# A change to a kernel

A Trainium2 kernel in raw Bass. Each change is traced through the code before it is run; then its result is given, and at the end why.

## The inputs

The reference program's inputs, by name, type and shape:

~~~text
x: float32 [4, 512, 128]
ctx_1024: float32 [4, 32, 128]
L0_attn_gate_w: float32 [128, 1, 7]
L0_attn_gate_b: float32 [128]
L0_attn_cand_w: float32 [128, 1, 7]
L0_attn_cand_b: float32 [128]
L0_attn_log_decay: float32 [128]
L0_attn_out_w: float32 [128, 128]
L0_attn_out_b: float32 [128]
L0_attn_norm_w: float32 [128]
L0_xattn_ln1_g: float32 [128]
L0_xattn_ln1_b: float32 [128]
L0_xattn_ln2_g: float32 [128]
L0_xattn_ln2_b: float32 [128]
L0_xattn_Wq: float32 [128, 1024]
L0_xattn_Wkv: float32 [128, 2048]
L0_xattn_Wo: float32 [1024, 128]
L0_ffn_Wq: float32 [128, 128]
L0_ffn_bq: float32 [128]
L0_ffn_Wk: float32 [128, 128]
L0_ffn_bk: float32 [128]
L0_ffn_Wv: float32 [128, 128]
L0_ffn_bv: float32 [128]
L0_ffn_Wo: float32 [128, 128]
L0_ffn_bo: float32 [128]
L0_ffn_router_w: float32 [128, 1]
L0_ffn_router_b: float32 [1]
L0_ffn_W1: float32 [4, 128, 512]
L0_ffn_b1: float32 [4, 512]
L0_ffn_W2: float32 [4, 512, 128]
L0_ffn_b2: float32 [4, 128]
L0_ffn_ln1_g: float32 [128]
L0_ffn_ln1_b: float32 [128]
L0_ffn_ln2_g: float32 [128]
L0_ffn_ln2_b: float32 [128]
L1_attn_norm1_w: float32 [128]
L1_attn_norm2_w: float32 [128]
L1_attn_conv_w: float32 [128, 4]
L1_attn_conv_b: float32 [128]
L1_attn_wq: float32 [128, 128]
L1_attn_wk: float32 [128, 128]
L1_attn_wv: float32 [128, 128]
L1_attn_wb: float32 [128, 16]
L1_attn_wa: float32 [128, 16]
L1_attn_wo: float32 [128, 128]
L1_attn_wg: float32 [128, 345]
L1_attn_wu: float32 [128, 345]
L1_attn_wd: float32 [345, 128]
L1_xattn_Wq: float32 [128, 128]
L1_xattn_bq: float32 [128]
L1_xattn_Wk: float32 [128, 128]
L1_xattn_bk: float32 [128]
L1_xattn_Wv: float32 [128, 128]
L1_xattn_bv: float32 [128]
L1_xattn_Wo: float32 [128, 128]
L1_xattn_bo: float32 [128]
L1_ffn_ln1_w: float32 [128]
L1_ffn_ln2_w: float32 [128]
L1_ffn_wqkv: float32 [192, 128]
L1_ffn_wo: float32 [128, 128]
L1_ffn_gate_w: float32 [8, 128]
L1_ffn_w13: float32 [8, 512, 128]
L1_ffn_w2: float32 [8, 128, 256]
~~~

## The kernel

This version passes the check below. Parts that the changes do not touch are left out, as marked.

~~~python
from contextlib import ExitStack
import numpy as np
import concourse.bass as bass
from concourse import mybir
ALU = mybir.AluOpType
ACT = mybir.ActivationFunctionType
AX = mybir.AxisListType
F32 = mybir.dt.float32
I32 = mybir.dt.int32
BF16 = mybir.dt.bfloat16
B, T, D = 4, 512, 128
H, HD = 16, 8
XH, XD = 16, 64
S = 32
KEYS = T + S
QB = T // 128
# ... lines 17 to 29 left out
OUT_LAG = 8
# ... lines 31 to 57 left out
def program(nc, xT, ctxT, vecs, groups, out, stages=6):
    ctx = ExitStack()
    with ctx:
# ... lines 61 to 63 left out
        def sem(name):
            if name not in sem_of:
                sem_of[name] = ctx.enter_context(nc.semaphore(name))
            return sem_of[name]
        vec = sb("vec", NVEC)
        x_cur = sb("x_cur", B * T).rearrange("p (b t) -> p b t", b=B)
        x_aux = sb("x_aux", B * T).rearrange("p (b t) -> p b t", b=B)
        cent = sb("cent", B * T).rearrange("p (b t) -> p b t", b=B)
# ... lines 72 to 78 left out
        place = {"wB": reg1, "wD": reg1, "wM0": reg2, "wM1": reg2}
# ... lines 80 to 82 left out
        wt = {}
# ... lines 84 to 90 left out
        arena = sb("arena", arena_cols)
        ps = ctx.enter_context(nc.psum_tensor("ps", [128, 8, 512], F32))
        def v(name, i=0, n=1):
            c = VEC[name][0] + i
            return vec[:, c:c + n]
        class Carve:
            def __init__(self):
                self.at = 0
            def __call__(self, cols):
                a = arena[:, self.at:self.at + cols]
                self.at += cols
                assert self.at <= arena_cols, self.at
                return a
        ident, ones = wt["ident"], wt["ones"]
        class Norm:
# ... lines 106 to 124 left out
                e.matmul(ps[:, slot, 0:w], wt["centre"], src, start=True, stop=True).then_inc(sem("norm_mean"), 1)
# ... lines 126 to 140 left out
            def act_root(self, e, n):
                _, _, w, slot = self.chunks[n]
# ... lines 143 to 146 left out
            def dve_square(self, e, n):
                c = self.centred(n)
                _, _, w, slot = self.chunks[n]
# ... lines 150 to 157 left out
            def dve_scale(self, e, n):
                dst, c = self.chunks[n][1], self.centred(n)
# ... lines 160 to 179 left out
            def done(self, n):
                return sem("norm_done"), self.first + n + 1
        counts = {x: 0 for x in ("mean", "act", "sq")}
        def make_norm(*a, **k):
            n = Norm(*a, **k)
            N, A = len(n.chunks), len(n.on_act)
            n.first_mean, n.before = counts["mean"], n.first
            n.first_act, n.first_sq = counts["act"], counts["sq"]
            counts["mean"] += N if n.mean else 0
            counts["act"] += A
            counts["sq"] += N - A
            return n
# ... lines 192 to 223 left out
        def add_norms(*norms):
            items = [(n, b) for n in norms for b in range(len(n.chunks))]
            for n in norms[1:]:
                n.before = norms[0].first
            pe_steps.append(norm_pe(items))
            act_steps.append(norm_act(items))
            dve_steps.append(norm_dve(items))
        def batches(src, dst):
            return [(src[:, b, :], dst[:, b, :], T, b) for b in range(B)]
        def counted(name, base=0, step=1):
            return [(sem(name), base + step * (b + 1)) for b in range(B)]
        pe_steps, act_steps, dve_steps, pool_steps, sp_steps = [], [], [], [], []
        final = None
# ... lines 237 to 244 left out
        P = TAPS // 2
# ... lines 246 to 262 left out
        n_ctx = make_norm([(ctx_in[:, :], ctx_ln[:, :], B * S, 3)], [(sem("load_ctx"), 16)], gain="x_ln1_g",
                          bias="x_ln1_b", other_table=True)
        def b1_dve(e):
# ... lines 266 to 270 left out
            for n, (acc, w, b0) in enumerate(((cand, "cand_w", 0), (gate, "gate_w", PB))):
                for k in range(TAPS):
                    src = x_pad[:, b0:, k:k + T]
# ... lines 274 to 336 left out
        if stages >= 2:
# ... lines 338 to 372 left out
            f_normed, f_squared, f_rooted = sem("f_normed"), sem("f_squared"), sem("f_rooted")
# ... lines 374 to 404 left out
            at7 = {u: n_ + 1 for n_, u in enumerate(uses7)}
            assert len(at7) == len(uses7) == 3 * XP + B + 8 * B
            qk_before = {u: n_ for n_, u in enumerate([u for u in uses7 if u[0] in ("q", "k", "m", "s", "fq", "fk")])}
# ... lines 408 to 416 left out
            def b2_pe(e):
                def free7(use):
                    if at7[use] > 1:
                        e.wait_ge(sem("bank7_read"), at7[use] - 1)
# ... lines 421 to 425 left out
                             start=True, stop=True).then_inc(sem("bank7_written"), 1)
                def early(use):
                    kind, b = use
                    free7(use)
                    if kind == "m":
                        e.wait_ge(sem("bank7_read"), at7["out", b])
                        lhs, rhs = wt["centre"], x_aux[:, b, :]
                    elif kind == "s":
                        e.wait_ge(f_squared, b + 1)
                        lhs, rhs = ones, f_dev
                    else:
                        e.wait_ge(sem("load_wC"), 16)
                        e.wait_ge(f_normed, b + 1)
                        lhs, rhs = wt["f_Wq" if kind == "fq" else "f_Wk"], x_cur[:, b, :]
                    e.matmul(ps[:, 7, :], lhs, rhs, start=True, stop=True).then_inc(sem("bank7_written"), 1)
# ... lines 441 to 448 left out
                    e.wait_ge(sem("bank7_read"), at7["k", n])
# ... lines 450 to 578 left out
            def b2_act(e):
# ... lines 580 to 585 left out
                def exp(P, r):
# ... lines 587 to 589 left out
                    at_ = 2 * P % 4 + r
                    e.activation(prob_of(P, r).rearrange("p (a k) -> p a k", a=2), score_banks(r), ACT.Exp,
                                 bias=x_neg[:, at_:at_ + 1], accum_out=x_sums[:, at_:at_ + 1]).then_inc(sem("exp_done"), 1)
# ... lines 593 to 614 left out
                        f_root(e, early_at(i - 1)[1], sem("bank7_written"), qk_before[early_at(i - 1)] + 1,
                               sem("bank7_read"), at7[early_at(i - 1)])
# ... lines 617 to 622 left out
            def b2_dve(e):
# ... lines 624 to 631 left out
                def normalise(P):
                    at_ = 2 * P % 4
# ... lines 634 to 639 left out
                    e.wait_ge(sem("bank7_written"), qk_before["q", n] + 1)
                    if n >= 2:
                        e.wait_ge(sem("scored"), (n - 1) * 8)
                    e.tensor_scalar(x_qq[:, n % 2, :], ps[:, 7, :], 0.125, None, ALU.mult).then_inc(sem("bank7_read"), 1)
                def k_read(n):
                    e.wait_ge(sem("bank7_written"), qk_before["k", n] + 1)
                    for r in range(2):
                        i = e.tensor_copy(x_kt[64 * r:64 * r + 64, n % 2, MAIN[r]:MAIN[r] + T], ps[64 * r:64 * r + 64, 7, :])
                    i.then_inc(sem("bank7_read"), 1)
                def pv_read(g):
# ... lines 650 to 652 left out
                    e.tensor_copy(ot_of(g % 8), ps[:, 7, :]).then_inc(sem("bank7_read"), 1)
# ... lines 654 to 658 left out
                def total(b):
                    e.wait_ge(sem("b2_out"), b + 1)
                    e.tensor_tensor(x_aux[:, b, :], ps[:, 7, :], x_cur[:, b, :], ALU.add).then_inc(sem("bank7_read"), 1)
                def early_read(i):
                    if i % 4 == 3 and early_at(i - 2) and early_at(i - 2)[0] == "s":
                        f_scale(e, early_at(i - 2)[1])
                    for use in ([early_at(i - 1)] if i % 4 == 2 else [early_at(i)] if i % 4 == 3 else []):
                        if not use:
                            continue
                        kind, b = use
                        count = qk_before[use] + 1
                        if kind == "m":
                            e.wait_ge(sem("pv_done"), 24)
                            f_square(e, b, sem("bank7_written"), count, sem("bank7_read"), at7[use])
                        elif kind == "fq":
                            e.wait_ge(sem("bank7_written"), count)
                            e.tensor_scalar(f_scr[:, 0, :], ps[:, 7, :], v("f_bq"), HD ** -0.5, ALU.add,
                                            ALU.mult).then_inc(sem("bank7_read"), 1)
                        elif kind == "fk":
                            e.wait_ge(sem("bank7_written"), count)
                            e.tensor_scalar(f_scr[:, 2, :], ps[:, 7, :], v("f_bk"), None,
                                            ALU.add).then_inc(sem("bank7_read"), 1)
# ... lines 681 to 712 left out
            def b2_pool(e):
                e.wait_ge(*b1_done)
                for n in range(XP):
# ... lines 716 to 719 left out
                    for r in range(2):
                        at_ = T * (1 - r)
                        i = e.tensor_copy(x_kt[64 * r:64 * r + 64, n % 2, at_:at_ + S],
# ... lines 723 to 730 left out
            act_steps.append(b2_act)
            dve_steps.append(b2_dve)
# ... lines 733 to 739 stand in the diff
            S1, S2 = 3, 2
            ROWS = 9 * HD
            NQ = 4 if rope else 2
            RAW_AT = LAG + PV_AT + 13
            STEPS = 16 * NG + RAW_AT - 4
            QUARTER = 4 * T // 2
            def tile(x):
                return x.bitcast(BF16).rearrange("p (h t) -> p h t", h=4)
            if early is not None:
                at_ = lambda a, n: arena[:, a:a + n]
                quarters = [[at_(14592 + QUARTER * n, QUARTER) for n in range(4)]
                            + [at_(22784 + QUARTER * n, QUARTER) for n in range(2)]
                            + [reg2[:, 4096 + QUARTER * n:4096 + QUARTER * (n + 1)] for n in range(2)],
                            [at_(QUARTER * n, QUARTER) for n in range(8)]]
                p_t, vv, parts, comb = at_(8192, 8 * T), at_(18688, 8 * T), at_(12288, 3 * T), at_(13824, T)
                turned, m_sb, m_pad, m_rest = at_(25856, 2 * T), at_(26880, T), at_(27392, 48), at_(27440, 16)
# ... lines 756 to 765 stand in the diff
            q_pack, k_pack = packs
            p_t = p_t.rearrange("p (s t) -> p s t", s=8)
            vv = vv.rearrange("p (a k h n) -> p a k h n", a=2, k=4, h=H)
            parts, parts_0 = (x.bitcast(BF16).rearrange("p (w i t) -> p w i t", w=2, i=3) for x in (parts, parts_0))
            turned = turned.rearrange("p (a c r) -> p a c r", a=2, r=32)
            comb = comb.rearrange("p (c r) -> p c r", r=32)
            m_rest = m_rest.rearrange("p (h q) -> p h q", h=4)
            m_pad = m_pad.bitcast(BF16).rearrange("p (a q i h) -> p a q i h", a=2, q=4, i=3)
            m_sb = m_sb.bitcast(BF16).rearrange("p (a t) -> p a t", a=2)[0:12]
            ident_bf = wt_bf[:, 0:128]
            ones_row = p_t[0:3, 7, 0:T // 2].bitcast(BF16)
# ... lines 777 to 780 left out
            (score, max_done, score2, exp_done, m_split, m_rows, part_done, written, b7_read, split_q, split_k,
             parts_out) = (
                sem(f"{tag}_{x}") for x in ("score", "max", "score2", "exp", "m_split", "m_rows", "part", "written",
                                            "b7_read", "split_q", "split_k", "parts_out"))
            m_turned, m_copied, raw_turned, rs_done, comb_done, ot_done, qk_ready = (
                sem(f"narrow_{x}") for x in ("m_turned", "m_copied", "raw_turned", "rs_done", "comb", "ot", "qk_ready"))
            groups_0, batches_0 = nth * NG, nth * B
            ready_0 = -2 if early is not None else 2 * batches_0 - 2
            packed = [sem(f"packed{hg}") for hg in range(4)]
# ... lines 790 to 811 left out
            at7 = {u: n_ + 1 for n_, u in enumerate(uses)}
            def keys(u):
# ... lines 814 to 827 stand in the diff
                hg, h, q = G % 4, u // 4, u % 4
                if u == 0:
# ... lines 830 to 832 left out
                pack = (G // 4) % 2
                i = e.matmul(ps[:, step % S1, 0:keys(u)], q_pack[pack][hg][0:ROWS, h, q * 128:q * 128 + 128],
                             k_pack[pack][hg][0:ROWS, h, 0:keys(u)], start=True, stop=not causal,
# ... lines 836 to 856 left out
            def pe(e):
                e.wait_ge(sem("load_" + load), 16)
                def pv(n_):
# ... lines 860 to 862 left out
                    if p == 0:
                        e.wait_ge(b7_read, at7["v", b, 0])
# ... lines 865 to 867 left out
                    for j in range(4):
                        i = e.matmul(ps[32 * j:32 * j + 32, 5, q0:T], vv[:, b % 2, p, G % 4 * 4 + j, :],
                                     p_t[:, n_ % 2 * 4 + j, q0:T], start=(p == 0), stop=(p == 3),
                                     skip_group_check=True)
                    i.then_inc(part_done, 1)
                def out(b):
# ... lines 874 to 881 stand in the diff
                        score_step(e, step)
                    extra = EXTRA.get(step)
                    if extra and extra[0] == "m":
                        e.wait_ge(*b2_done)
                        e.wait_ge(b7_read, at7[extra] - 1)
                        e.matmul(ps[:, 7, :], wt["centre"], x_aux[:, B - 1, :], start=True, stop=True).then_inc(written, 1)
                    if extra and extra[0] == "s":
# ... lines 889 to 894 stand in the diff
                        hg, h, k = G2 % 4, u % 4, u // 4
                        if u == 0:
                            e.wait_ge(m_rows, 16 * (G2 + 1))
                            if G2 == 0:
                                e.wait_ge(ones_rows, 128 * (nth + 1))
                        if m >= S2:
                            e.wait_ge(exp_done, m - S2 + 1)
                        elif early is not None:
                            e.wait_ge(b7_read, at7["qk", 1, NQ - 1])
                        pack = (G2 // 4) % 2
# ... lines 905 to 918 left out
                    if v_of(step) and v_of(step)[0] == "v":
                        b = v_of(step)[1]
                        if early is not None and b == 0:
                            e.wait_ge(*b2_done)
                        e.wait_ge(b7_read, at7["v", b, 0] - 1)
                        for k in range(4):
                            i = e.matmul(ps[:, 7, k * 128:k * 128 + 128], src[:, b, k * 128:k * 128 + 128], wt[wv],
                                         start=True, stop=True)
                        i.then_inc(written, 1)
                    g, r = raw_group(step)
                    if r == 5 and g >= 0 and g % 4 == 3 and g < NG - 1:
# ... lines 930 to 941 stand in the diff
                        e.wait_ge(m_turned, groups_0 + G)
                        if G >= 3:
                            e.wait_ge(m_rows, 16 * (G - 2))
                        e.copy(m_sb[:, (G - 1) % 2, :], ps[0:12, 6, :]).then_inc(m_copied, 1)
                    if u == 8 and 1 <= G <= NG:
# ... lines 947 to 949 left out
                        e.dma_start(q_pack[(G - 1) // 4 % 2][(G - 1) % 4][ROWS:ROWS + 3, :, :],
                                    m_sb[:, (G - 1) % 2, :]).then_inc(m_rows, 16)
                    m = step - LAG
                    if 0 <= m < 16 * NG:
# ... lines 954 to 957 left out
                        e.activation(p_t[:, m % 8, q0:T], ps[:, S1 + m % S2, q0:T], ACT.Exp).then_inc(exp_done, 1)
            def split(e, b, which):
                for step in range(4):
                    for w in which:
                        s_, base = (split_q, split_k)[w], 4 * b
                        scr_, part = (split_scr, scr_1, dev, dev)[b], (parts if b else parts_0)[:, w, :, :]
                        x, rest = scr_[:, 2 * w, :], scr_[:, 2 * w + 1, :]
                        if step == 0:
                            if early is not None and b == 0:
                                e.wait_ge(*f_written[("fq", "fk")[w]])
                            else:
                                e.wait_ge(qk_ready, ready_0 + 2 * b + w + 1)
                            if b:
                                e.wait_ge(parts_out, 16 * 8 * b)
                            i = e.tensor_copy(part[:, 0, :], x)
                        else:
                            e.wait_ge(s_, base + step)
                            if step == 1:
                                i = e.tensor_tensor(rest, x, part[:, 0, :], ALU.subtract)
                            elif step == 2:
                                i = e.tensor_copy(part[:, 1, :], rest)
                            else:
                                i = e.tensor_tensor(part[:, 2, :], rest, part[:, 1, :], ALU.subtract)
                        i.then_inc(s_, 1)
            def qk_read(e, b, j):
                to = scr_1 if b == 1 else dev
                e.wait_ge(written, at7["qk", b, j])
                if b and j == 0:
                    e.wait_ge(split_q, 4 * b)
                    e.wait_ge(split_k, 4 * b)
                bank = ps[:, bank_of(b, j), :]
                if rope:
                    e.scalar_tensor_tensor(out=to[:, j, :], in0=bank, scalar=SC if j < 2 else 1.0,
                                           in1=wt["sin" if j % 2 else "cos"], op0=ALU.mult,
                                           op1=ALU.mult).then_inc(b7_read, 1)
                    if j % 2:
                        e.wait_ge(b7_read, at7["qk", b, j])
                        e.tensor_tensor(to[:, j - 1, :], to[:, j - 1, :], to[:, j, :],
                                        ALU.add).then_inc(qk_ready, 1)
                else:
                    if j == 0:
                        i = e.tensor_scalar(to[:, 0, :], bank, v("f_bq"), SC, ALU.add, ALU.mult)
                    else:
                        i = e.tensor_scalar(to[:, 2, :], bank, v("f_bk"), None, ALU.add)
                    i.then_inc(b7_read, 1)
                    e.wait_ge(b7_read, at7["qk", b, j])
                    e.nop().then_inc(qk_ready, 1)
# ... lines 1005 to 1011 left out
            def dve(e):
                def total(b):
                    e.wait_ge(written, at7["out", b, 0])
                    if bias_v:
                        o = e.scalar_tensor_tensor(out=dst[:, b, :], in0=ps[:, 7, :], scalar=v("f_bo"),
                                                   in1=x_cur[:, b, :], op0=ALU.add, op1=ALU.add)
                    else:
                        o = e.tensor_tensor(dst[:, b, :], ps[:, 7, :], x_cur[:, b, :], ALU.add)
                    o.then_inc(b7_read, 1)
                def turn_back(b):
                    e.wait_ge(comb_done, groups_0 + 4 * (b + 1))
# ... lines 1023 to 1032 stand in the diff
                    if use[0] == "m":
                        f_square(e, B - 1, written, at7[use], b7_read, at7[use])
                    if use[0] == "s":
# ... lines 1036 to 1041 stand in the diff
                            e.wait_ge(part_done, 4 * g + 4)
                            if g >= 2:
                                e.wait_ge(comb_done, groups_0 + g - 1)
                            e.transpose(turned[:, g % 2].rearrange("p c r -> p (c r)"),
                                        ps[:, 5, :]).then_inc(raw_turned, 1)
                        if r == 1:
# ... lines 1048 to 1050 left out
                            e.reciprocal(rs, turned[:, g % 2, :, HD]).then_inc(rs_done, 1)
# ... lines 1052 to 1058 left out
                    if use and use[0] == "v":
                        b = use[1]
                        e.wait_ge(written, at7["v", b, 0])
                        e.wait_ge(vv_set, 3 * (nth + 1))
# ... lines 1063 to 1066 left out
                        if bias_v:
                            bias = wt[bias_v].rearrange("p (h d) -> p h d", h=H).unsqueeze(1).to_broadcast(
                                [128, 4, H, HD])
                            e.tensor_tensor(out_v, in_v, bias, ALU.add).then_inc(b7_read, 1)
                        else:
                            e.tensor_copy(out_v, in_v).then_inc(b7_read, 1)
                turn_back(B - 1)
                total(B - 1)
            def pool(e):
                def split_max(G):
                    base = 4 * G
                    m_t, pad = nm[:, G % 2], m_pad[:, G % 2].rearrange("p q i h -> p i h q")
# ... lines 1079 to 1083 left out
                    e.tensor_tensor(m_rest, m_t, pad[:, 0], ALU.subtract).then_inc(m_split, 1)
                    e.wait_ge(m_split, base + 2)
                    e.tensor_copy(pad[:, 1], m_rest).then_inc(m_split, 1)
# ... lines 1087 to 1093 stand in the diff
                if early is not None:
                    split(e, 1, (0, 1))
                    split_max(0)
                    e.wait_ge(sem("pv_done"), XP)
                e.memset(vv[:, 0, :, :, :], 0.0).then_inc(vv_set, 1)
                e.memset(vv[:, 1, :, :, :], 0.0).then_inc(vv_set, 1)
                e.wait_ge(vv_set, 3 * nth + 2)
                e.memset(vv[:, :, :, :, HD:HD + 1].rearrange("p a k h n -> p (a k h) n"), 1.0).then_inc(vv_set, 1)
# ... lines 1102 to 1114 left out
            def pack(e, b, w, hg):
                heads = slice(4 * hg, 4 * hg + 4)
                for j in range(3):
                    r = 8 * j if w else 0
                    e.dma_start(packs[w][b % 2][hg][24 * j:24 * j + 24, :, :], scr[b, w, r:r + 24].rearrange(
                        "r (h t) -> r h t", h=H)[:, heads, :]).then_inc(packed[hg], 16)
            def sp(e):
                for b in range(B):
                    for i, ready in ((0, 1), (1, 3), (2, 4)):
                        for w in range(2):
                            e.wait_ge((split_q, split_k)[w], 4 * b + ready)
                            for r in ((i, i + 3) if w and i < 2 else (i,)):
                                e.dma_start(scr[b, w, 8 * r:8 * r + 8].rearrange("d (h t) -> (d h) t", h=H),
                                            (parts if b else parts_0)[:, w, i, :]).then_inc(parts_out, 16)
                    e.wait_ge(parts_out, 16 * 8 * (b + 1))
                    if early is not None and b < 2:
                        e.wait_ge(sem("pv_done"), (24, XP)[b])
                    for hg in range(4):
                        if b:
# ... lines 1134 to 1140 stand in the diff
                        for a in range(2):
                            if a and early is not None:
                                e.wait_ge(sem("pv_done"), XP)
                            for hg in range(4):
                                e.dma_start(k_pack[a][hg][ROWS:ROWS + 3, :, :],
                                            ones_row.unsqueeze(1).to_broadcast([3, 4, T])).then_inc(ones_rows, 16)
            if early is not None:
                def split_0(e):
                    split(e, 0, (0, 1))
# ... lines 1150 to 1155 stand in the diff
            pool_steps.append(pool)
            sp_steps.append(sp)
            return [(b7_read, at7["out", b, 0]) for b in range(B)]
        if stages >= 3:
            b3_res = narrow(0, x_cur, [(f_normed, b + 1) for b in range(B)], x_aux, "b3", "wC", "f_Wq", "f_Wk", "f_Wv",
                            "f_Wo", bias_v="f_bv", early=early_parts, head=head_steps)
            n3 = make_norm(batches(x_aux, x_aux), b3_res, gain="f_ln1_g", bias="f_ln1_b")
            add_norms(n3)
            c = Carve()
# ... lines 1165 to 1169 left out
            NI = E0 * C0
            def moe_pe(e):
                e.wait_ge(sem("load_wM0"), 16)
                def route(b):
                    e.wait_ge(*n3.done(b))
                    if b == 0:
                        e.wait_ge(*n3.done(3))
# ... lines 1177 to 1199 left out
            def moe_act(e):
                for n in range(B * NI):
# ... lines 1202 to 1204 left out
                    e.activation(act_r[:, n % 4, :], ps[:, n % 4, :], ACT.Relu,
                                 bias=v("f_b1", n % NI)).then_inc(sem("relu_done"), 1)
# ... lines 1207 to 1246 left out
                        e.wait_ge(sem("load_wF"), 16)
# ... lines 1248 to 1265 left out
        def gated(tag, per, rows, src, src_done, w_gate, w_up, w_down, act_r, weight=None, load=None, weight_ready=None,
                  extra=None):
# ... lines 1268 to 1333 left out
        if stages >= 4:
# ... lines 1335 to 1348 left out
            M = B * NB
# ... lines 1350 to 1354 left out
            qk = c(10 * M)
# ... lines 1356 to 1451 left out
            def b4_act(e):
# ... lines 1453 to 1455 left out
                e.activation(split_i(g_alpha), tokens_by_i(ps[:, 0:B, :]), ACT.Sigmoid,
                             bias=v("four")).then_inc(sem("b4_act_read"), 1)
# ... lines 1458 to 1460 left out
                for n_, (sq, r, first) in enumerate(((k_sq, r_k, 2 * B), (q_sq, r_q, 4 * B))):
# ... lines 1462 to 1464 left out
                    for b in range(B):
                        x, done = r[:, b * T:b * T + T], n_ * B + b + 1
# ... lines 1467 to 1489 left out
                for n_ in range(NB - 1):
                    for a, js in enumerate(halves):
                        if n_:
                            e.wait_ge(state[a], n_)
                        e.activation(rank1[:, n_ % 2, js, :, BL], hist[:, n_, js, :], ACT.Copy,
                                     scale=gamma[:, n_:n_ + 1]).then_inc(carry[a], 1)
# ... lines 1496 to 1610 left out
            for oc, (n0, size) in enumerate(OUT):
                at_ = n0 + size + (OUT_LAG if size == 32 else 4)
# ... lines 1613 to 1659 left out
            def b4_pe2(e):
# ... lines 1661 to 1666 left out
                for oc, (n0, size) in enumerate(OUT):
# ... lines 1668 to 1670 left out
                    if oc:
                        e.wait_ge(sem("b4_oprod"), OUT_OPS * oc)
# ... lines 1673 to 1681 left out
                    if oc >= 4:
                        e.wait_ge(sem("b4_h"), oc - 3)
                    for step in range(OUT_OPS):
                        e.wait_ge(sem("b4_oprod"), OUT_OPS * oc + step + 1)
                        if step < 8:
                            lhs, rhs = wt["o_wide"][:, step % 4 * 128:step % 4 * 128 + 128], o_prod[:, step, :, 0:cols_]
                        else:
                            lhs = wt["o_own"]
# ... lines 1690 to 1700 left out
            n = make_norm([(x_aux[:, b, :], hn[:, b, :], T, b) for b in range(B)], [(sem("b4_h"), len(OUT))] * B, gain="norm2_w",
# ... lines 1702 to 1711 left out
            final = n
        if stages >= 5:
            c = Carve()
# ... lines 1715 to 1718 left out
            pc = c(4 * T).rearrange("p (a h s) -> p a h s", a=4, h=H)
            ptc = c(2 * 4 * T).rearrange("p (a c q) -> p a c q", a=2, c=4)
            oc = c(2 * T).rearrange("p (a t) -> p a t", a=2)
# ... lines 1722 to 1727 stand in the diff
                e.wait_ge(sem("load_ctx"), 16)
                e.matmul(ps[:, 4, 0:B * S], wt["c_Wk"], ctx_in[:, :], start=True, stop=True).then_inc(sem("b5_proj"), 1)
                for b in range(B):
                    for r in range(4):
                        i = e.matmul(ps[32 * r:32 * r + 32, 5, b * 128:b * 128 + 128], ctx_in[:, b * S:b * S + S],
                                     wt["c_Wv"], start=True, stop=True)
                i.then_inc(sem("b5_proj"), 1)
                for b in range(B):
                    e.matmul(ps[:, b, :], wt["c_Wq"], x_cur[:, b, :], start=True, stop=True).then_inc(sem("b5_proj"), 1)
                e.wait_ge(sem("b5_exp"), B)
                e.wait_ge(sem("b5_blocks"), 1)
                def pv(b):
                    e.wait_ge(sem("b5_evac"), QB * (b + 1))
# ... lines 1741 to 1743 left out
                        i = e.matmul(ps[:, 4 + b % 2, :], vblk[:, b, k, :], ptc[:, b % 2, k, :], start=(k == 0),
                                     stop=(k == 3))
# ... lines 1746 to 1756 stand in the diff
                            e.wait_ge(sem("b5_shift"), n_ - 1)
                        e.matmul(ps[:, n_ % 2, :], qc[:, b, q * 128:q * 128 + 128], kblk[:, b, :, :], start=True,
                                 stop=True).then_inc(sem("b5_score"), 1)
                    if 3 <= n_ < N5 + 3:
# ... lines 1761 to 1763 left out
                            e.wait_ge(sem("b5_evac"), m - 1)
                        for k in range(4):
# ... lines 1766 to 1784 stand in the diff
                        if b >= 2 and q == 0:
                            e.wait_ge(sem("b5_pv"), b - 1)
                        e.copy(ptc[:, b % 2, :, q * 128:q * 128 + 128],
                               ps[:, 2 + m % 2, :].rearrange("p (k q) -> p k q", k=4)).then_inc(sem("b5_evac"), 1)
            def b5_dve(e):
# ... lines 1790 to 1793 left out
                for b in range(B):
                    e.tensor_tensor(kblk[:, b, :, :], kc[:, b, :].unsqueeze(1).to_broadcast([128, H, S]),
                                    v("head_mask", 0, H).unsqueeze(2).to_broadcast([128, H, S]), ALU.mult)
                    i = e.tensor_tensor(vblk[:, b, :, :],
                                        ps[:, 5, b * 128:b * 128 + 128].unsqueeze(1).to_broadcast([128, 4, 128]),
                                        wt["v_mask"].rearrange("p (c n) -> p c n", c=4), ALU.mult)
                i.then_inc(sem("b5_blocks"), 1)
                def heads(b):
                    e.wait_ge(sem("b5_pv"), b + 1)
                    if b >= 2:
                        e.wait_ge(sem("b5_out"), b - 1)
                    e.tensor_scalar(oc[:, b % 2, :], ps[:, 4 + b % 2, :], v("c_bv"), None,
# ... lines 1806 to 1815 stand in the diff
                        e.wait_ge(sem("b5_score"), n_ + 1)
                        link(e, e.tensor_reduce(st5[:, 0, a, :], score, AX.X, ALU.max))
                        if n_ >= 4:
                            e.wait_ge(sem("b5_turn"), n_ - 3)
                        e.tensor_tensor(pc[:, a, :, :], score, hs(st5[:, 0, a, :]),
                                        ALU.subtract).then_inc(sem("b5_shift"), 1)
                    if 1 <= n_ <= N5:
                        m, a = n_ - 1, (n_ - 1) % 4
# ... lines 1824 to 1833 stand in the diff
                    e.wait_ge(sem("b5_recip"), n_ + 1)
                    e.tensor_tensor(pc[:, a, :, :], pc[:, a, :, :],
                                    st5[:, 2, a, :].unsqueeze(2).to_broadcast([128, H, S]),
                                    ALU.mult).then_inc(sem("b5_prob"), 1)
            pool_steps.append(b5_pool)
# ... lines 1839 to 1851 stand in the diff
            add_norms(n7)
            wide_w = c(2 * E1 * T).rearrange("p (a e t) -> p a e t", a=2, e=E1)
            act6 = c(4 * T).rearrange("p (s t) -> p s t", s=4)
            w_pad = c(QB * 128).rearrange("p (q n) -> p q n", q=QB)
            w_T = c(T // 2).bitcast(BF16)
            sel_bf = c(E1 * 64).bitcast(BF16)
            w_mid, w_rest = (c(QB * E1).rearrange("p (q e) -> p q e", q=QB) for _ in range(2))
            w_part = c(3 * QB * E1 // 2).bitcast(BF16).rearrange("p (i q e) -> p i q e", i=3, q=QB)
            r8 = [c(QB * E1).rearrange("p (q e) -> p q e", q=QB) for _ in range(6)]
            r1 = [c(QB) for _ in range(8)]
# ... lines 1862 to 1881 left out
            def r_exp(e, b):
                e.wait_ge(sem("r_shift"), b + 1)
                e.activation(r8[0], r8[0], ACT.Exp).then_inc(sem("r_exp"), 1)
# ... lines 1885 to 1976 left out
            def w13_of(i, half):
                ex, k = i // C1, i % C1
                at_ = ex * 512 + half * 256 + k * 128
# ... lines 1980 to 1987 left out
            final = n
# ... lines 1989 to 1996 left out
        def _(eng):
# ... lines 1998 to 2000 left out
        def _(eng):
# ... lines 2002 to 2004 left out
        def _(eng):
# ... lines 2006 to 2008 left out
        def _(eng):
# ... lines 2010 to 2012 left out
        def _(eng):
# ... lines 2014 to 2020 left out
def by_dim(w, axis):
    parts = w.shape[:axis] + (H, HD) + w.shape[axis + 1:]
# ... lines 2023 to 2047 left out
    for n, (_, w) in VEC.items():
# ... lines 2049 to 2118 left out
~~~

## The check

Each version is built for the chip and then run in the instruction-level simulator with its race detector on. The run must end, and the outputs must be finite and agree with the reference within bounds. A version can fail by a data race, a semaphore race, a deadlock, NaN or inf, wrong values, a read of memory that it has not written, or a refusal by the build. The simulator fills memory that was never written with NaN and refuses most reads of bytes that still belong to an earlier tile.

## Change 1, to the kernel above

~~~diff
--- before.py
+++ after.py
@@ -733,7 +733,7 @@
             pool_steps.append(b2_pool)
             f_written = {x: (sem("bank7_read"), at7[x, 0]) for x in ("fq", "fk")}
             b2_done = (sem("bank7_read"), at7["out", B - 1])
-        def narrow(nth, src, src_ready, dst, tag, load, wq, wk, wv, wo, bias_v=None, rope=None, early=None, head=0):
+        def narrow(nth, src, src_ready, dst, tag, load, wq, wk, wv, wo, bias_v=None, rope=None, early=None, head=0, border=None):
             causal = rope is not None
             SC = HD ** -0.5
             NG, LAG = B * 4, 32
@@ -756,10 +756,10 @@
                 parts_0, split_scr = at_(22784, 3 * T), f_scr
                 scr_1 = at_(0, 4 * T).rearrange("p (s t) -> p s t", s=4)
             else:
-                c = Carve()
-                quarters = [[c(QUARTER) for _ in range(8)] for _ in range(2)]
-                p_t, vv, parts, comb = c(8 * T), c(8 * T), c(3 * T), c(T)
-                turned, m_sb, m_pad, m_rest = c(2 * T), c(T), c(48), c(16)
+                at_ = lambda a, n: arena[:, a:a + n]
+                quarters = [[at_(13632 + QUARTER * n, QUARTER) for n in range(8)], [at_(QUARTER * n, QUARTER) for n in range(8)]]
+                p_t, vv, parts, comb = at_(8192, 8 * T), at_(21824, 8 * T), at_(25920, 3 * T), at_(12288, T)
+                turned, m_sb, m_pad, m_rest = place["wE"][:, :], at_(27456, T), at_(27968, 48), at_(28016, 16)
                 parts_0, split_scr = parts, dev
                 scr_1 = dev
             packs = [[[tile(quarters[a][2 * hg + w]) for hg in range(4)] for a in range(2)] for w in range(2)]
@@ -814,14 +814,19 @@
                 return (u % 4 + 1) * 128 if causal else T
             mats = [wt[w] for w in ([wq, rope[0], wk, rope[1]] if rope else [wq, wk])]
             def bank_of(b, j):
-                return 4 + j if b == 0 else 3 if b == 1 and early is not None else 7
+                return j % 2 if b == 0 else 3 if b == 1 and early is not None else 7
             def qk(e, b, j):
                 if b:
                     e.wait_ge(*src_ready[b])
+                    if border is not None and b == 1 and j == 0:
+                        e.wait_ge(*border["bank7"])
                     if at7["qk", b, j] > 1:
                         e.wait_ge(b7_read, at7["qk", b, j] - 1)
                 else:
-                    e.wait_ge(*src_ready[j])
+                    e.wait_ge(*src_ready[0])
+                    e.wait_ge(sem("b5_shift"), B * QB)
+                    if j >= 2:
+                        e.wait_ge(b7_read, at7["qk", b, j - 2])
                 e.matmul(ps[:, bank_of(b, j), :], mats[j], src[:, b, :], start=True, stop=True).then_inc(written, 1)
             def score_step(e, step):
                 G, u = step // 16, step % 16
@@ -874,8 +879,6 @@
                     e.wait_ge(ot_done, batches_0 + b + 1)
                     e.wait_ge(b7_read, at7["out", b, 0] - 1)
                     e.matmul(ps[:, 7, :], wt[wo], ot, start=True, stop=True).then_inc(written, 1)
-                for j in range(0 if early is not None else NQ):
-                    qk(e, 0, j)
                 for step in range(head, STEPS):
                     G, u = step // 16, step % 16
                     if G < NG:
@@ -889,6 +892,8 @@
                         e.wait_ge(f_squared, B)
                         e.wait_ge(b7_read, at7[extra] - 1)
                         e.matmul(ps[:, 7, :], ones, f_dev, start=True, stop=True).then_inc(written, 1)
+                    if border is not None and step == 2:
+                        border["pe_last"](e)
                     m = step - LAG
                     if 0 <= m < 16 * NG:
                         G2 = m // 16
@@ -930,12 +935,10 @@
                         out(g // 4)
                 out(B - 1)
             def act(e):
-                if early is None:
-                    e.wait_ge(parts_out, 16 * 8)
-                    for hg in range(4):
-                        pack(e, 0, 1, hg)
                 for step in range(STEPS):
                     G, u = step // 16, step % 16
+                    if border is not None and step == 2:
+                        border["act_last"](e)
                     if EXTRA.get(step, " ")[0] == "s":
                         f_root(e, B - 1, written, at7[EXTRA[step]], b7_read, at7[EXTRA[step]])
                     if u == 7 and 1 <= G <= NG:
@@ -1023,10 +1026,6 @@
                     if b:
                         e.wait_ge(written, at7["out", b - 1, 0])
                     e.transpose(ot, comb.rearrange("p c r -> p (c r)")).then_inc(ot_done, 1)
-                if early is None:
-                    for j in range(NQ):
-                        qk_read(e, 0, j)
-                    split(e, 0, (0, 1))
                 for step in range(head, STEPS):
                     G, u = step // 16, step % 16
                     use = EXTRA.get(step - 1, " ")
@@ -1036,6 +1035,8 @@
                         f_scale(e, B - 1)
                     if G < NG:
                         max_step(e, step)
+                    if border is not None and step == 3:
+                        border["dve_last"](e)
                     g, r = raw_group(step)
                     if 0 <= g < NG:
                         if r == 0:
@@ -1087,7 +1088,7 @@
                     e.wait_ge(m_split, base + 3)
                     e.tensor_tensor(pad[:, 2], m_rest, pad[:, 1], ALU.subtract).then_inc(m_split, 1)
                 if early is None:
-                    e.wait_ge(*src_ready[B - 1])
+                    e.wait_ge(sem("b5_sum"), B)
                 else:
                     e.wait_ge(sem("ctx_turned"), XPAIRS - 2)
                 e.memset(ones_row, 1.0).then_inc(ones_set, 1)
@@ -1134,7 +1135,7 @@
                             e.wait_ge(packed[hg], 16 * 6 * (batches_0 + b))
                         if b >= 2:
                             e.wait_ge(score2, 64 * (b - 2) + 16 * (hg + 1))
-                        for w in range(2 if b or early is not None else 1):
+                        for w in range(2):
                             pack(e, b, w, hg)
                     if b == 0:
                         e.wait_ge(ones_set, nth + 1)
@@ -1150,6 +1151,8 @@
                     e.wait_ge(split_q, 4)
                     e.wait_ge(split_k, 4)
                 early.update(pool_split=split_0, pe_qk=qk, dve_qk=qk_read, dve=max_step, pe=head_step)
+            if border is not None:
+                border.update(pe_qk=qk, dve_qk=qk_read, split=split)
             pe_steps.append(pe)
             act_steps.append(act)
             dve_steps.append(dve)
@@ -1722,6 +1725,46 @@
             st5 = c(3 * 4 * H).rearrange("p (k a h) -> p k a h", k=3, a=4)
             fin5 = final
             N5 = B * QB
+            border = {}
+            g_cent, g_dev = cent[:, 0, :], cent[:, 1, :]
+            bank7_w, bank7_r = sem("bank7_written"), sem("bank7_read")
+            w_0, r_0 = len(qk_before), len(at7)
+            def g_use(kind, b):
+                return 3 * b + ("m", "s", "t").index(kind) + 1
+            def g_norms(b):
+                return [(f_normed, B + 2 * b + k) for k in (1, 2)]
+            def g_pe(e, kind, b):
+                if kind == "m":
+                    e.wait_ge(sem("b5_sum"), b + 1)
+                else:
+                    e.wait_ge(f_squared, B + 2 * b + (1 if kind == "s" else 2))
+                e.wait_ge(bank7_r, r_0 + g_use(kind, b) - 1)
+                lhs, rhs = (wt["centre"], x_aux[:, b, :]) if kind == "m" else (ones, g_dev)
+                e.matmul(ps[:, 7, :], lhs, rhs, start=True, stop=True).then_inc(bank7_w, 1)
+            def g_square(e, kind, b):
+                if kind == "s":
+                    e.wait_ge(bank7_r, r_0 + g_use("m", b))
+                    if b:
+                        e.wait_ge(*g_norms(b - 1)[1])
+                else:
+                    e.wait_ge(*g_norms(b)[0])
+                e.activation(g_dev, g_cent if kind == "s" else x_cur[:, b, :], ACT.Square).then_inc(f_squared, 1)
+            def g_root(e, kind, b):
+                e.wait_ge(bank7_w, w_0 + g_use(kind, b))
+                e.activation(g_dev, ps[:, 7, :], ACT.Ln, bias=v("eps5")).then_inc(bank7_r, 1)
+                e.wait_ge(bank7_r, r_0 + g_use(kind, b))
+                e.activation(g_dev, g_dev, ACT.Exp, scale=-0.5).then_inc(f_rooted, 1)
+            def g_centred(e, b):
+                e.wait_ge(bank7_w, w_0 + g_use("m", b))
+                e.tensor_copy(g_cent, ps[:, 7, :]).then_inc(bank7_r, 1)
+            def g_scale(e, kind, b):
+                e.wait_ge(f_rooted, B + 2 * b + (1 if kind == "s" else 2))
+                if kind == "s":
+                    e.wait_ge(bank7_r, r_0 + g_use("s", b))
+                    e.tensor_tensor(x_cur[:, b, :], g_cent, g_dev, ALU.mult).then_inc(f_normed, 1)
+                else:
+                    e.scalar_tensor_tensor(out=x_aux[:, b, :], in0=x_cur[:, b, :], scalar=v("m_ln1_w"), in1=g_dev,
+                                           op0=ALU.mult, op1=ALU.mult).then_inc(f_normed, 1)
             def b5_pe(e):
                 e.wait_ge(sem("load_wE"), 16)
                 e.wait_ge(*fin5.done(B - 1))
@@ -1746,11 +1789,12 @@
                     i.then_inc(sem("b5_pv"), 1)
                 def outp(b):
                     e.wait_ge(sem("b5_heads"), b + 1)
-                    if b >= 2:
-                        e.wait_ge(sem("b5_sum"), b - 1)
-                    e.matmul(ps[:, 6 + b % 2, :], wt["c_Wo"], oc[:, b % 2, :], start=True,
+                    if b:
+                        e.wait_ge(sem("b5_sum"), b)
+                    e.matmul(ps[:, 6, :], wt["c_Wo"], oc[:, b % 2, :], start=True,
                              stop=True).then_inc(sem("b5_out"), 1)
-                for n_ in range(N5 + 7):
+                e.wait_ge(sem("load_wF"), 16)
+                for n_ in range(N5 + 10):
                     b, q = n_ // QB, n_ % QB
                     if n_ < N5:
                         if n_ >= 2:
@@ -1766,19 +1810,28 @@
                             i = e.transpose(ps[:, 2 + m % 2, k * 128:k * 128 + 128], pc[:, m % 4, 4 * k:4 * k + 4, :],
                                             ident)
                         i.then_inc(sem("b5_turn"), 1)
-                    if n_ >= 8 and (n_ - 8) % 4 == 0:
+                    if (n_ - 8) % 4 == 0 and 0 <= (n_ - 8) // 4 < B:
                         pv((n_ - 8) // 4)
-                    if n_ >= 10 and (n_ - 10) % 4 == 0:
+                    if (n_ - 10) % 4 == 0 and 0 <= (n_ - 10) // 4 < B:
                         outp((n_ - 10) // 4)
+                    if n_ in (N5 + 1, N5 + 2):
+                        for j in range(2):
+                            border["pe_qk"](e, 0, 2 * (n_ - N5 - 1) + j)
+                    for kind, at_ in (("m", 12), ("s", 13), ("t", 15)):
+                        if (n_ - at_) % 4 == 0 and 0 <= (n_ - at_) // 4 < B:
+                            g_pe(e, kind, (n_ - at_) // 4)
             def b5_act(e):
                 for b in range(B):
                     e.wait_ge(sem("b5_proj"), 3 + b)
                     e.activation(qc[:, b, :], ps[:, b, :], ACT.Identity, bias=v("c_bq")).then_inc(sem("b5_exp"), 1)
-                for n_ in range(N5 + 3):
+                for n_ in range(N5 + 12):
+                    for step, kind, at_ in ((g_root, "t", 16), (g_square, "s", 13), (g_root, "s", 14), (g_square, "t", 15)):
+                        if (n_ - at_) % 4 == 0 and 0 <= (n_ - at_) // 4 < B:
+                            step(e, kind, (n_ - at_) // 4)
                     if n_ < N5:
                         e.wait_ge(sem("b5_shift"), n_ + 1)
                         e.activation(pc[:, n_ % 4, :, :], pc[:, n_ % 4, :, :], ACT.Exp).then_inc(sem("b5_exp"), 1)
-                    if n_ >= 3:
+                    if 3 <= n_ < N5 + 3:
                         m = n_ - 3
                         b, q = m // QB, m % QB
                         e.wait_ge(sem("b5_turn"), m + 1)
@@ -1806,10 +1859,10 @@
                                     ALU.add).then_inc(sem("b5_heads"), 1)
                 def total(b):
                     e.wait_ge(sem("b5_out"), b + 1)
-                    e.scalar_tensor_tensor(out=x_aux[:, b, :], in0=ps[:, 6 + b % 2, :], scalar=v("c_bo"),
+                    e.scalar_tensor_tensor(out=x_aux[:, b, :], in0=ps[:, 6, :], scalar=v("c_bo"),
                                            in1=x_cur[:, b, :], op0=ALU.add, op1=ALU.add).then_inc(sem("b5_sum"), 1)
                 hs = lambda x: x.unsqueeze(2).to_broadcast([128, H, S])
-                for n_ in range(N5 + 8):
+                for n_ in range(N5 + 11):
                     if n_ < N5:
                         a = n_ % 4
                         score = ps[:, n_ % 2, :].rearrange("p (h s) -> p h s", h=H)
@@ -1824,10 +1877,21 @@
                         e.wait_ge(sem("b5_exp"), B + m + 1)
                         link(e, e.tensor_reduce(st5[:, 1, a, :], pc[:, a, :, :], AX.X, ALU.add))
                         e.reciprocal(st5[:, 2, a, :], st5[:, 1, a, :]).then_inc(sem("b5_recip"), 1)
-                    if n_ >= 9 and (n_ - 9) % 4 == 0:
+                    if (n_ - 9) % 4 == 0 and 0 <= (n_ - 9) // 4 < B:
                         heads((n_ - 9) // 4)
-                    if n_ >= 11 and (n_ - 11) % 4 == 0:
+                    if (n_ - 11) % 4 == 0 and 0 <= (n_ - 11) // 4 < B:
                         total((n_ - 11) // 4)
+                    if (n_ - 16) % 4 == 0 and 0 <= (n_ - 16) // 4 < B:
+                        g_scale(e, "t", (n_ - 16) // 4)
+                    if (n_ - 12) % 4 == 0 and 0 <= (n_ - 12) // 4 < B:
+                        g_centred(e, (n_ - 12) // 4)
+                    if (n_ - 14) % 4 == 0 and 0 <= (n_ - 14) // 4 < B:
+                        g_scale(e, "s", (n_ - 14) // 4)
+                    if n_ in (N5 + 1, N5 + 2):
+                        for j in range(2):
+                            border["dve_qk"](e, 0, 2 * (n_ - N5 - 1) + j)
+                    if n_ == N5 + 3:
+                        border["split"](e, 0, (0, 1))
             def b5_pool(e):
                 for n_ in range(N5):
                     a = n_ % 4
@@ -1839,13 +1903,10 @@
             pe_steps.append(b5_pe)
             act_steps.append(b5_act)
             dve_steps.append(b5_dve)
-            n = make_norm(batches(x_aux, x_cur), counted("b5_sum"))
-            final = n
-        if stages >= 6:
-            n6 = make_norm(batches(x_cur, x_aux), [final.done(b) for b in range(B)], gain="m_ln1_w", mean=False)
-            add_norms(n, n6)
-            b6_res = narrow(1, x_aux, [n6.done(b) for b in range(B)], x_aux, "b6", "wF", "m_q", "m_k", "m_v", "m_wo",
-                            rope=("m_qr", "m_kr"))
+            border.update(pe_last=lambda e: g_pe(e, "t", B - 1), act_last=lambda e: g_root(e, "t", B - 1),
+                          dve_last=lambda e: g_scale(e, "t", B - 1), bank7=(bank7_r, r_0 + 3 * B))
+            b6_res = narrow(1, x_aux, [g_norms(b)[1] for b in range(B)], x_aux, "b6", "wF", "m_q", "m_k", "m_v", "m_wo",
+                            rope=("m_qr", "m_kr"), border=border)
             c = Carve()
             hn6 = c(B * T).rearrange("p (b t) -> p b t", b=B)
             n7 = make_norm(batches(x_aux, hn6), b6_res, gain="m_ln2_w", mean=False)
~~~

### Trace

1. The diff, in order:
   - `narrow` gains `border`.
   - Its non-early arena map becomes fixed offsets. `turned` moves to `place["wE"]`.
   - `bank_of(0, j)` goes from 4+j to j%2, and `qk` gets new waits.
   - The qk prologue, its reads, the split and the ACT packs for b=0 leave `narrow`; SP now issues both packs.
   - `border` hooks are added at PE step 2, ACT step 2 and DVE step 3.
   - The pool wait becomes `b5_sum` ≥ B.
   - Block 5 gains the two norms (`g_*`) on bank 7 and `cent` slots 0 and 1. `outp` uses only bank 6, and the loops lengthen.
   - The Norm objects n and n6 go.

2. Arena map, with QUARTER=1024.
   - quarters[1] is 0..8192, p_t 8192..12288, comb 12288..12800, quarters[0] 13632..21824, vv 21824..25920, parts 25920..27456.
   - m_sb runs to 27968, m_pad to 28016, m_rest to 28032.
   - Nothing overlaps. The old carve reached 28224, so this fits.
   - `turned` needs 1024 columns. wE holds c_Wk, c_Wv, c_Wq, c_Wo (4×128) and v_mask (4×128, from its rearrange with [128,4,128]), which makes 1024. The `place` entry itself is in left-out lines.

3. What does block 5 still hold when the new owners write?
   - Printed: pc 2048, ptc 4096, oc 1024, st5 192.
   - Operand shapes give kc 128, kblk 2048, vblk 2048 and qc 2048. The total is 13632, exactly where quarters[0] starts.
   - The split at DVE n=19 writes parts at 25920, and SP packs b=0 into quarters[0]. Both lie above block 5.
   - ones_row is 11776..12032, inside ptc. Its pool memset waits `b5_sum` ≥ 4, and total(3) follows `b5_out` 4, heads(3) and pv(3), so the ptc reads are over.
   - The k_pack[1] ones rows wait `ones_set`, behind the same point. This closes.

4. Does `turned` overwrite live weights? DVE first transposes into it in raw group 0, after total(3) waited `b5_out` 4. The last c_Wo read is outp(3). v_mask was read by DVE earlier, before `b5_blocks`. It closes.

5. Counters.
   - f_normed, f_squared and f_rooted stand at B after block 3's batch B-1.
   - The g steps use B+2b+1 and B+2b+2, up to B+8=12.
   - bank7_written starts at `len(qk_before)`, since only those kinds are waited on through it. bank7_read starts at `len(at7)`, the outer dictionary; `narrow`'s own at7 is local.
   - g_use gives m,s,t = 1,2,3 for b=0 and 10,11,12 for b=3.
   - PE issues m at 12+4b, s at 13+4b, t at 15+4b and the next m at 16+4b, which matches.
   - bank7_read is raised by DVE (m) and ACT (s,t). Each PE matmul waits for the previous use, so two increments are never open together.
   - f_squared passes from DVE to ACT only after B has been reached. There is no semaphore race.

6. b=0 by hand.
   - DVE 11: total(0), b5_sum 1.
   - PE 12: m0 needs b5_sum 1 and bank7_read r_0.
   - DVE 12: copy to g_cent, bank7_read r_0+1.
   - ACT 13: Square into g_dev, f_squared 5. It stands before exp 13 and needs only DVE 12.
   - PE 13: s0. ACT 14: Ln then Exp, with a wait on bank7_read r_0+2 between, f_rooted 5.
   - DVE 14: x_cur written, f_normed 5.
   - ACT 15: Square, f_squared 6. PE 15: t0. ACT 16: root, f_rooted 6. DVE 16: x_aux[0], f_normed 6.

7. Can those waits cycle with the softmax?
   - DVE 14 needs score 14, turn 11 and exp 13 first; all come from earlier steps.
   - PE 13 needs shift 12 (DVE 11), prob 11 (recip 11 at DVE 11) and evac 9 (ACT 11).
   - PE 16's m1 needs ACT 16's root of t0, which waits only for PE 15.
   - ACT 17 waits f_normed 6 (DVE 16). No cycle.

8. Is g_dev or g_cent overwritten while read?
   - Square "s" for b≥1 waits `g_norms(b-1)[1]`, the last DVE read of g_dev. Square "t" waits `g_norms(b)[0]`.
   - The Ln write waits bank7_written, so PE has read g_dev.
   - The next g_cent copy follows PE's m matmul, ordered behind t's bank7_read. It closes.
   - The Trainium skill's VectorE page says DRAIN does not make a same-engine read-after-write safe. g_cent to g_scale has the wait on use "s", beyond use "m". x_cur to the "t" scale passes through f_normed, ACT and f_rooted.

9. Early qk at PE 17 and 18.
   - j=0,1 go to banks 0 and 1 after f_normed 6 and b5_shift 16, when the last scores have been read.
   - j=2,3 wait b7_read for j-2.
   - DVE 17 reads j=0,1 and DVE 18 reads j=2,3. g_scale s1 at DVE 18 needs PE 17's s1, issued after qk 1, and that waits on nothing from DVE 18.
   - Split at DVE 19 needs qk_ready 7 and 8, with ready_0=6. Both arrive.
   - Is `dev` the same memory as `cent`? Its allocation is left out, but Norm needs centred values and deviation separately, so nothing printed makes them overlap.

10. Other banks.
    - outp(b) on bank 6 waits `b5_sum` ≥ b, so total(b-1) has read it. The m(3) matmul waits b5_sum 4 before `narrow` uses bank 6.
    - Bank 2's score step follows pv(3)'s b5_evac 16. Banks 4 and 5 are free after heads.
    - Score step 0 writes bank 0 after `packed`, which follows the split, hence all qk reads. The PSUM page's two-engine collision rule is respected.

11. Loop ends.
    - PE runs to n=25 (s3), ACT to 27 (Square t3), DVE to 26 (scale s3).
    - The rest are hooks: PE step 2 waits f_squared 12, ACT step 2 reads bank 7, DVE step 3 scales. PE step 3's score matmul needs only DVE step 0's max. No deadlock.

12. Does a narrow use of bank 7 meet ACT's read of t3?
    - `qk(1, 0)` waits `border["bank7"]`, r_0+12. A "v" for b=0 has no such wait and is safe if it follows qk(1,0) in the schedule. If qk(1,0) stood before step 2 it would hang.
    - The step tables are left out, so neither failure follows from the printed lines.

13. Removed waits.
    - ACT's `parts_out` 128 before packing is kept by SP's own wait. packed still grows 96 per batch and head group.
    - load_wF is waited on in b5_pe, and the mixture block already waits for it, so that load is not held behind block 6.
    - n7 writes hn6 at 0..2048 over q_pack[1] only after DVE's total(3).

14. Weighing. No certain fault appears. The riskiest access is ACT's last bank 7 read against the first narrow matmul there, closed by `e.wait_ge(*border["bank7"])` in `qk`, provided that matmul is first. The forecast is that the version passes.

Verdict before the run: it passes the check (chance of passing: 76 in 100).

### Result

The version passed the check. It also gave the right result on a Trainium2 chip.

## Why change 1 passed

A near version failed with a data race:

~~~text
RaceCondition: Single-core race (core 0)
WRITE(arena) without proper synchronization with prior op READ(arena) which is PE instruction #3828, but this WRITE is only synchronized with PE instructions through #3820. The current op is SDMA packets on HWDGE queue of SP (qSPDynamicHW) engines 0,1,2,3,4,5,6,7,8,9,10,11 (#157 on engine 0).
Prior Instruction I-6729 :  PE Matmult wait:S[b5_sum]>=3 out=[dt.float32@ps_set+3072:[[4096, 128], [1, 512]]] in=[dt.float32@arena_set+12928:[[28288, 128], [1, 512]], dt.float32@wE_sb_set+384:[[1024, 128], [1, 128]]] start_tensor_calc=True stop_tensor_calc=True tile_size=(128, 128) tile_position=(0, 0)  update:S[b5_out]++1
[cut]
~~~

From that version to this one:

~~~diff
--- before.py
+++ after.py
@@ -758,7 +758,7 @@
             else:
                 at_ = lambda a, n: arena[:, a:a + n]
-                quarters = [[at_(12544 + QUARTER * n, QUARTER) for n in range(8)], [at_(QUARTER * n, QUARTER) for n in range(8)]]
-                p_t, vv, parts, comb = at_(8192, 8 * T), at_(20736, 8 * T), at_(24832, 3 * T), place["wE"][:, 0:T]
-                turned, m_sb, m_pad, m_rest = at_(26368, 2 * T), place["wE"][:, T:2 * T], at_(27392, 48), at_(27440, 16)
+                quarters = [[at_(13632 + QUARTER * n, QUARTER) for n in range(8)], [at_(QUARTER * n, QUARTER) for n in range(8)]]
+                p_t, vv, parts, comb = at_(8192, 8 * T), at_(21824, 8 * T), at_(25920, 3 * T), at_(12288, T)
+                turned, m_sb, m_pad, m_rest = place["wE"][:, :], at_(27456, T), at_(27968, 48), at_(28016, 16)
                 parts_0, split_scr = parts, dev
                 scr_1 = dev
~~~

The easiest place to break is the arena. Block 5's carve holds kc 128, kblk 2048, vblk 2048, qc 2048, pc 2048, ptc 4096, oc 1024 and st5 192 columns, so oc is 12416..13440 and the total is 13632. `border["split"](e, 0, (0, 1))` runs at DVE step 19. SP may then pack batch 0, while `outp(3)` is issued only at PE step 22. No wait in that packing covers `outp(3)`, so separate memory is what protects it. `at_(13632 + QUARTER * n, QUARTER)` starts exactly past block 5.

The near version started `quarters[0]` at 12544. Its message names PE I-6729, which waits `S[b5_sum]>=3` and reads arena 12928, the second oc slot, with `c_Wo`: this is `outp(3)`. The unordered write comes from SP's DMA queue. It is likely the first quarter's pack, 12544..13568: its 24 rows split over 12 engines by the Trainium skill's DMA page, and the message lists 12. The rule, that a write needs order after an earlier read of the same bytes, comes from the message; the addresses come from the code. `quarters[1]` and `p_t` stayed, the other regions moved to make room, and `turned` took all of wE, where it is first written after `total(3)`.

The trace in hindsight. The forecast was right. Step 3 decided it: its sum of 13632 is correct, and the message's 12928 confirms oc's place.

Step 7 is false at "all come from earlier steps": DVE 14 waits `b5_score` 15, which PE step 14 raises.

Step 13 is false at "over q_pack[1]": columns 0..2048 are the first two quarters, `q_pack[1][0]` and `k_pack[1][0]`.

Step 14 names bank 7 as riskiest, while the near version broke in the arena.

Steps 9 (`dev` against `cent`), 10 (`packed`), 11 (the max wait) and 12 (the step tables) rested on left-out lines. The pass finds no race or hang there in the simulator, and the chip result was right.

To carry over. When a block's first DMA writes are moved ahead of the previous block's last steps, add up the previous block's carve in columns and check that each early-written region starts past it or waits for the last reader.
